# A change to a kernel

A Trainium2 kernel in Tile for eight cores. Each change is traced through the code before it is run; then its result is given, and at the end why.

## The inputs

From the reference program:

~~~python
kernel_name = 'mk_xattn_seq_d1_seqx_r2_015b94'
~~~

The reference program's inputs, by name, type and shape, before any split over the cores:

~~~text
x: bfloat16 [2, 2048, 640]
ctx_2048: bfloat16 [2, 77, 1024]
L0_xattn_Wq: bfloat16 [640, 640]
L0_xattn_Wk: bfloat16 [640, 1024]
L0_xattn_Wv: bfloat16 [640, 1024]
L0_xattn_Wk_ip: bfloat16 [640, 1024]
L0_xattn_Wv_ip: bfloat16 [640, 1024]
L0_xattn_Wo: bfloat16 [640, 640]
L0_xattn_bo: bfloat16 [640]
~~~

## The kernel

This version passes the check below.

~~~python
import math
from concourse import mybir, bass
from concourse.libnrt import PhysicalAddress, get_dma_mask_from_physical, logical_to_physical_core_id
E = mybir.EngineType
BF = mybir.dt.bfloat16
F32 = mybir.dt.float32
AF = mybir.ActivationFunctionType
ALU = mybir.AluOpType
L = 77
H = 20
D = 32
C = 640
CC = 1024
NCH = 4
MW = 5 * 33
ORD = (0, 1, 4, 2, 3)
POS = {t: i for i, t in enumerate(ORD)}
def input_shard_spec():
    quarter = (("core_b", "hbm"), None)
    return {
        "x": ("core_a", ("core_b", "hbm"), None),
        "ctx_2048": ("core_a", None, None),
        "L0_xattn_Wk": quarter,
        "L0_xattn_Wv": quarter,
        "L0_xattn_Wq": quarter,
        "L0_xattn_Wo": quarter,
    }
def _phys(arm, r):
    return logical_to_physical_core_id(r, arm.node_id_4, trn_type="TRN2")
def kernel(tc, ins, outs):
    nc = tc.nc
    x, ctx = ins["x"], ins["ctx_2048"]
    wk, wv, wq, wo, bo = (ins["L0_xattn_" + n] for n in ("Wk", "Wv", "Wq", "Wo", "bo"))
    out = outs[0]
    scale = 1.0 / math.sqrt(D)
    with tc.sbuf_pool(name="const", bufs=1) as cp, tc.psum_pool(name="pmisc", bufs=4) as pm, \
            tc.psum_pool(name="psc", bufs=1) as psc, tc.sbuf_pool(name="work", bufs=2) as wp, \
            tc.manual_schedule(engines={E.PE, E.Activation, E.DVE, E.Pool}):
        ctx_sb = cp.tile([L, CC], BF, name="ctx_sb")
        wk_sb, wv_sb = (cp.tile([80, 2, CC], BF, name=f"{n}_sb") for n in ("wk", "wv"))
        wq_sb, wo_sb = (cp.tile([80, 2, C], BF, name=f"{n}_sb") for n in ("wq", "wo"))
        x_sb = [cp.tile([128, C], BF, name=f"x_sb{c}") for c in range(NCH)]
        bo_sb = cp.tile([128, C], BF, name="bo_sb")
        xb = [cp.tile([128, C], F32, name=f"xb{c}") for c in range(NCH)]
        def wload(eng, dst, src):
            return eng.dma_start(out=dst[:], in_=src[:, :].rearrange("(j p) c -> p j c", p=80))
        def xload(c, eng=nc.sync):
            return eng.dma_start(out=x_sb[c][:], in_=x[0, 128 * c:128 * c + 128, :])
        wload(nc.sync, wq_sb, wq)
        xload(0, nc.scalar)
        nc.sync.dma_start(out=ctx_sb[:], in_=ctx[0, :, :])
        wload(nc.scalar, wk_sb, wk)
        wload(nc.sync, wv_sb, wv)
        nc.scalar.preload_act_table(AF.Exp)
        late = [wload(nc.sync, wo_sb, wo)] + [xload(c) for c in range(1, NCH)] + [
            nc.sync.dma_start(out=bo_sb[:], in_=bo[:].partition_broadcast(128))]
        warm = cp.tile([128, 128], BF, name="warm")
        nc.vector.memset(warm[:], 0.0)
        ident = cp.tile([128, 128], BF, name="ident")
        nc.gpsimd.memset(ident[:], 0.0)
        nc.gpsimd.affine_select(out=ident[:], in_=ident[:], pattern=[[-1, 128]], compare_op=ALU.not_equal,
                                fill=1.0, base=0, channel_multiplier=1)
        msg = cp.tile([L, MW], BF, name="msg")
        nc.vector.memset(msg[:], 1.0)
        wqm = cp.tile([128, 5, 160], BF, name="wqm")
        wom = cp.tile([128, 5, 160], BF, name="wom")
        kv = cp.tile([L, 4, MW], BF, name="kv")
        wqT = cp.tile([128, 4, 5, 160], BF, name="wqT")
        woT = cp.tile([128, 4, 5, 160], BF, name="woT")
        wq4 = cp.tile([128, 5, 128], BF, name="wq4")
        ctxT = cp.tile([128, 8, L], BF, name="ctxT")
        wkvT = cp.tile([128, 8, 2, 160], BF, name="wkvT")
        mka = cp.tile([128, L], BF, name="mka")
        mkb = cp.tile([32, L], BF, name="mkb")
        kT = cp.tile([128, 4, L], BF, name="kT")
        kT4 = cp.tile([128, L], BF, name="kT4")
        xT = [cp.tile([128, 5, 128], BF, name=f"xT{c}") for c in range(NCH)]
        every = [[cp.tile([128, 8, 320], BF, name=f"every{c}_{n}") for n in range(2)] for c in range(NCH)]
        V, S = nc.vector.tensor_copy, nc.scalar.copy
        pw = psc.tile([128, 512], F32, tag="s", name="pw")
        for i in range(24):
            nc.tensor.matmul(pw[:, 0:128], lhsT=warm[:], rhs=warm[:], start=True, stop=True)
        def wtrans(src, dst):
            r = []
            for ks, cpy in (((0, 1), V), ((2, 3), S), ((4,), V)):
                pt = pm.tile([128, 2, 160], BF, tag="m", name="pt_w")
                for k in ks:
                    for j in range(2):
                        nc.tensor.transpose(pt[:, k - ks[0], 80 * j:80 * j + 80], src[:, j, 128 * k:128 * k + 128],
                                            ident[:80, :80])
                r.append(cpy(dst[:, ks[0]:ks[-1] + 1], pt[:, 0:len(ks)]))
            return r
        def dummy(n):
            for i in range(n):
                nc.tensor.matmul(pw[:, 0:128], lhsT=warm[:], rhs=warm[:], start=True, stop=True)
        def xtrans(c, cpy):
            pt = pm.tile([128, 5, 128], BF, tag="m", name="pt_x")
            for k in range(5):
                nc.tensor.transpose(pt[:, k, :], x_sb[c][:, 128 * k:128 * k + 128], ident[:])
            cpy(xT[c][:], pt[:])
        ev = wtrans(wq_sb, wqm)
        def after(ld, i):
            tc.add_manual_dep(ld.ins, i.ins.name, mybir.DependencyInfo(
                mybir.DependencyClass.Sync, mybir.DependencyReason.DATA), reason="behind an exchange")
        for ld in late[:2]:
            after(ld, ev[1])
            after(ld, ev[2])
        xtrans(0, V)
        dummy(2)
        pt = pm.tile([128, 8, 80], BF, tag="m", name="pt_ctx")
        for k in range(8):
            nc.tensor.transpose(pt[:, k, 0:L], ctx_sb[:, 128 * k:128 * k + 128], ident[:L, :L])
        V(ctxT[:], pt[:, :, 0:L])
        for w, src in enumerate((wk_sb, wv_sb)):
            for i in range(4):
                pt = pm.tile([128, 2, 160], BF, tag="m", name="pt_wkv")
                for k in range(2):
                    for j in range(2):
                        nc.tensor.transpose(pt[:, k, 80 * j:80 * j + 80],
                                            src[:, j, 256 * i + 128 * k:256 * i + 128 * k + 128], ident[:80, :80])
                (S if i % 2 else V)(wkvT[:, 2 * i:2 * i + 2, w], pt[:])
        pk = pm.tile([128, 2, 80], F32, tag="m", name="pk")
        for k in range(8):
            nc.tensor.matmul(pk[:, 0, 0:L], lhsT=wkvT[:, k, 0, 0:128], rhs=ctxT[:, k, :], start=(k == 0), stop=(k == 7))
        for k in range(8):
            nc.tensor.matmul(pk[0:32, 1, 0:L], lhsT=wkvT[:, k, 0, 128:160], rhs=ctxT[:, k, :],
                             start=(k == 0), stop=(k == 7))
        S(mka[:], pk[:, 0, 0:L])
        S(mkb[:], pk[0:32, 1, 0:L])
        pv = pm.tile([L, 160], F32, tag="m", name="pv")
        for k in range(8):
            nc.tensor.matmul(pv[:], lhsT=ctxT[:, k, :], rhs=wkvT[:, k, 1], start=(k == 0), stop=(k == 7))
        ev = V(msg[:].rearrange("p (t e) -> p t e", e=33)[:, :, 0:32], pv[:].rearrange("p (t e) -> p t e", e=32))
        for ld in late[2:]:
            after(ld, ev)
        wtrans(wo_sb, wom)
        def flat(t):
            return t.rearrange("p k n -> p (k n)")
        with tc.collective(replica_groups=[list(range(8))], stream="w",
                           shared_outs=[kv[:], kT[:], kT4[:], wqT[:], woT[:]], sems=4) as cc:
            calls = [[(15, flat(wqm[:]), lambda q: flat(wqT[:, q]))],
                     [(7, mka[:], lambda q: kT[:, q, :]), (8, mkb[:], lambda q: kT4[32 * q:32 * q + 32, :])],
                     [(15, msg[:], lambda q: kv[:, q, :])],
                     [(15, flat(wom[:]), lambda q: flat(woT[:, q]))]]
            for arm in tc.SwitchCoreId([E.Pool], n=512):
                q = arm.logical % 4
                for i, moves in enumerate(calls):
                    ts = []
                    for j in range(4):
                        pa = PhysicalAddress.from_phys(_phys(arm, arm.logical - q + j))
                        ts += [bass.RemoteDMATransfer(
                            dma_engine_mask=m << (4 * ((j - q) % 4)), srcs=[s],
                            dsts=[bass.Dst(d(q), rid=pa.rid, pnc=pa.pnc, write_sem=cc.sems[i].sem)])
                            for m, s, d in moves]
                    cc.remote_dma_fused(ts)
            cc.wait_inc(cc.sems[0], 16, acquire=[wqT[:]])
            cc.wait_inc(cc.sems[1], 16, acquire=[kT[:], kT4[:]])
            cc.wait_inc(cc.sems[2], 16, acquire=[kv[:]])
            for c in range(NCH):
                nc.gpsimd.tensor_tensor(xb[c][:], x_sb[c][:], bo_sb[:], ALU.add)
            cc.wait_inc(cc.sems[3], 16, acquire=[woT[:]])
        V(wq4[:].rearrange("p k (q d) -> p q k d", q=4), wqT[:, :, :, 128:160])
        qTs = {}
        pqs = {}
        def q(c, *tiles):
            for i in tiles:
                i0, i1 = (0, 3) if i < 3 else (3, 5)
                if i == 0:
                    qTs[c] = wp.tile([128, 5, 128], BF, name="qT")
                if i == i0:
                    pqs[c] = pm.tile([128, 3, 128], F32, tag="m", name="pq")
                T = ORD[i]
                for k in range(5):
                    nc.tensor.matmul(pqs[c][:, i - i0, :], lhsT=wq4[:, k, :] if T == 4 else wqT[:, T, k, 0:128],
                                     rhs=xT[c][:, k, :], start=(k == 0), stop=(k == 4))
                if i == i1 - 1:
                    V(qTs[c][:, i0:i1], pqs[c][:, 0:i1 - i0])
        pTs = {}
        ats = {}
        def scores(c, i0, i1):
            if i0 == 0:
                pTs[c] = wp.tile([L, 5, 4, 128], BF, name="pT")
            st = psc.tile([128, 4, 512], F32, tag="s", name="st")
            for i in range(i0, i1):
                for g in range(4):
                    nc.tensor.matmul(st[0:L, g, 128 * (i - i0):128 * (i - i0) + 128],
                                     lhsT=(kT4[32 * g:32 * g + 32, :] if ORD[i] == 4 else
                                           kT[32 * g:32 * g + 32, ORD[i], :]), rhs=qTs[c][32 * g:32 * g + 32, i, :],
                                     start=True, stop=True)
            n = i1 - i0
            nc.scalar.activation(pTs[c][:, i0:i1].rearrange("p t q n -> p q t n"),
                                 st[0:L, :, 0:128 * n].rearrange("p q (t n) -> p q t n", n=128),
                                 AF.Exp, scale=scale)
        def av(c, b):
            if b == 0:
                ats[c] = wp.tile([128, 2, 10, 32], BF, name="at")
            pa = pm.tile([128, 10, 33], F32, tag="m", name="pa")
            for i in range(10):
                h = 10 * b + i
                q, t = h // 5, h % 5
                T, g = (q, t) if t < 4 else (4, q)
                nc.tensor.matmul(pa[:, i, :], lhsT=pTs[c][:, POS[T], g, :],
                                 rhs=kv[:, q, 33 * t:33 * t + 33], start=True, stop=True)
            rs = wp.tile([128, 10, 1], F32, name="rs")
            nc.vector.reciprocal(rs[:], pa[:, :, 32:33])
            nc.vector.tensor_tensor(ats[c][:, b], pa[:, :, 0:32], rs[:].to_broadcast([128, 10, 32]), ALU.mult)
        aTs = {}
        def atrans(c, k0, k1, cpy=V):
            atf = ats[c][:].rearrange("p b h d -> p (b h d)")
            if k0 == 0:
                aTs[c] = wp.tile([128, 5, 128], BF, name="aT")
            pt = pm.tile([128, 5, 128], BF, tag="m", name="pt_a")
            for k in range(k0, k1):
                nc.tensor.transpose(pt[:, k, :], atf[:, 128 * k:128 * k + 128], ident[:])
            cpy(aTs[c][:, k0:k1], pt[:, k0:k1])
        pos = {}
        def oproj(c, n, k0=0, k1=5):
            if k0 == 0:
                pos[c, n] = pm.tile([128, 2, 160], F32, tag="m", name="po")
            po = pos[c, n]
            for k in range(k0, k1):
                nc.tensor.matmul(po[:], lhsT=aTs[c][:, k, :], rhs=woT[:, 2 * n:2 * n + 2, k, :],
                                 start=(k == 0), stop=(k == 4))
            if k1 == 5:
                nc.vector.tensor_tensor(every[c][n][:, 0], po[:].rearrange("p a b -> p (a b)"),
                                        xb[c][:, 320 * n:320 * n + 320], ALU.add)
        def s_a(c):
            scores(c, 0, 3)
        def s_b(c):
            scores(c, 3, 5)
        q(0, 0, 1, 2, 3), xtrans(1, S), s_a(0)
        q(0, 4), q(1, 0, 1, 2), s_b(0), av(0, 0), q(1, 3, 4), av(0, 1)
        s_a(1), xtrans(2, V), atrans(0, 0, 5), q(2, 0, 1), oproj(0, 0), s_b(1), oproj(0, 1), av(1, 0), av(1, 1)
        q(2, 2), s_a(2), atrans(1, 0, 5), xtrans(3, S), q(2, 3, 4), s_b(2), oproj(1, 0), q(3, 0, 1, 2)
        av(2, 0), av(2, 1), s_a(3), oproj(1, 1), atrans(2, 0, 5), q(3, 3, 4), s_b(3), oproj(2, 0)
        av(3, 0), av(3, 1), oproj(2, 1), atrans(3, 0, 2, S), atrans(3, 2, 5, S)
        oproj(3, 0, 0, 2), oproj(3, 1, 0, 2), oproj(3, 0, 2, 5), oproj(3, 1, 2, 5)
        outv = out[:, :, :].flatten().rearrange("(r c p n f) -> c n p r f", r=8, c=NCH, p=128, n=2)
        pieces = [(c, n) for c in range(NCH) for n in range(2)]
        with tc.collective(replica_groups=[list(range(8))], shared_outs=[e[:, 1:8] for ev in every for e in ev],
                           sems=16) as cc:
            def sem(c, n, far):
                return cc.sems[4 * c + 2 * n + far]
            for arm in tc.SwitchCoreId([E.Pool, E.SP], n=512):
                rank = arm.logical % 8
                root = _phys(arm, arm.logical - rank)
                pa = PhysicalAddress.from_phys(root)
                if rank:
                    mask = get_dma_mask_from_physical(int(arm) % 128, root)
                    for c, n in pieces:
                        cc.remote_dma(every[c][n][:, rank, :], every[c][n][:, 0, :], remote_sem=sem(c, n, rank // 4),
                                      pid=pa.pnc, routing_id=pa.rid, dma_engine_mask=mask)
                else:
                    inc = [bin(get_dma_mask_from_physical(_phys(arm, arm.logical + r), root)).count("1")
                           for r in range(1, 8)]
                    cc.wait_entry_barrier(synchronizes=[e[:, 1:8] for ev in every for e in ev])
                    for c, n in pieces:
                        for far, (r0, r1) in enumerate(((0, 4), (4, 8))):
                            a0 = max(r0, 1)
                            cc.wait_inc(sem(c, n, far), sum(inc[a0 - 1:r1 - 1]), acquire=[every[c][n][:, a0:r1]])
                            nc.sync.dma_start(out=outv[c, n, :, r0:r1], in_=every[c][n][:, r0:r1])
~~~

## The check

Each version is built for the chip and then run in the instruction-level simulator with its race detector on. The run must end, and the outputs must be finite and agree with the reference within bounds. A version can fail by a data race, a semaphore race, a deadlock, NaN or inf, wrong values, a read of memory that it has not written, or a refusal by the build. The simulator fills memory that was never written with NaN and refuses most reads of bytes that still belong to an earlier tile. Tile gives a tile its slot at its first write; tiles of one tag take their slots in the order in which the code first writes them, while other ready work may be reordered; a deadlock over slots is found when the kernel is built.

## Change 1, to the kernel above

~~~diff
--- before.py
+++ after.py
@@ -13,8 +13,9 @@
 CC = 1024
 NCH = 4
 MW = 5 * 33
-ORD = (0, 1, 4, 2, 3)
-POS = {t: i for i, t in enumerate(ORD)}
+def _slot(T, g):
+    b = (T + g) % 5
+    return b, T - (T > (b + 1) % 5)
 def input_shard_spec():
     quarter = (("core_b", "hbm"), None)
     return {
@@ -22,7 +23,6 @@
         "ctx_2048": ("core_a", None, None),
         "L0_xattn_Wk": quarter,
         "L0_xattn_Wv": quarter,
-        "L0_xattn_Wq": quarter,
         "L0_xattn_Wo": quarter,
     }
 def _phys(arm, r):
@@ -33,12 +33,13 @@
     wk, wv, wq, wo, bo = (ins["L0_xattn_" + n] for n in ("Wk", "Wv", "Wq", "Wo", "bo"))
     out = outs[0]
     scale = 1.0 / math.sqrt(D)
-    with tc.sbuf_pool(name="const", bufs=1) as cp, tc.psum_pool(name="pmisc", bufs=4) as pm, \
+    with tc.sbuf_pool(name="const", bufs=1) as cp, tc.psum_pool(name="pmisc", bufs=3) as pm, \
             tc.psum_pool(name="psc", bufs=1) as psc, tc.sbuf_pool(name="work", bufs=2) as wp, \
             tc.manual_schedule(engines={E.PE, E.Activation, E.DVE, E.Pool}):
         ctx_sb = cp.tile([L, CC], BF, name="ctx_sb")
         wk_sb, wv_sb = (cp.tile([80, 2, CC], BF, name=f"{n}_sb") for n in ("wk", "wv"))
-        wq_sb, wo_sb = (cp.tile([80, 2, C], BF, name=f"{n}_sb") for n in ("wq", "wo"))
+        wo_sb = cp.tile([80, 2, C], BF, name="wo_sb")
+        wq_sb = [cp.tile([128, C], BF, name=f"wq_sb{t}") for t in range(5)]
         x_sb = [cp.tile([128, C], BF, name=f"x_sb{c}") for c in range(NCH)]
         bo_sb = cp.tile([128, C], BF, name="bo_sb")
         xb = [cp.tile([128, C], F32, name=f"xb{c}") for c in range(NCH)]
@@ -46,10 +47,17 @@
             return eng.dma_start(out=dst[:], in_=src[:, :].rearrange("(j p) c -> p j c", p=80))
         def xload(c, eng=nc.sync):
             return eng.dma_start(out=x_sb[c][:], in_=x[0, 128 * c:128 * c + 128, :])
-        wload(nc.sync, wq_sb, wq)
-        xload(0, nc.scalar)
+        def wqload(t):
+            if t < 4:
+                (nc.sync if t % 2 else nc.scalar).dma_start(out=wq_sb[t][:], in_=wq[160 * t:160 * t + 128, :])
+            else:
+                for g in range(4):
+                    (nc.sync if g % 2 else nc.scalar).dma_start(out=wq_sb[4][32 * g:32 * g + 32, :],
+                                                                in_=wq[160 * g + 128:160 * g + 160, :])
         nc.sync.dma_start(out=ctx_sb[:], in_=ctx[0, :, :])
         wload(nc.scalar, wk_sb, wk)
+        xload(0)
+        wqload(0), wqload(1), wqload(4), wqload(2), wqload(3)
         wload(nc.sync, wv_sb, wv)
         nc.scalar.preload_act_table(AF.Exp)
         late = [wload(nc.sync, wo_sb, wo)] + [xload(c) for c in range(1, NCH)] + [
@@ -62,12 +70,10 @@
                                 fill=1.0, base=0, channel_multiplier=1)
         msg = cp.tile([L, MW], BF, name="msg")
         nc.vector.memset(msg[:], 1.0)
-        wqm = cp.tile([128, 5, 160], BF, name="wqm")
         wom = cp.tile([128, 5, 160], BF, name="wom")
         kv = cp.tile([L, 4, MW], BF, name="kv")
-        wqT = cp.tile([128, 4, 5, 160], BF, name="wqT")
+        wqT = cp.tile([128, 5, 5, 128], BF, name="wqT")
         woT = cp.tile([128, 4, 5, 160], BF, name="woT")
-        wq4 = cp.tile([128, 5, 128], BF, name="wq4")
         ctxT = cp.tile([128, 8, L], BF, name="ctxT")
         wkvT = cp.tile([128, 8, 2, 160], BF, name="wkvT")
         mka = cp.tile([128, L], BF, name="mka")
@@ -82,8 +88,8 @@
             nc.tensor.matmul(pw[:, 0:128], lhsT=warm[:], rhs=warm[:], start=True, stop=True)
         def wtrans(src, dst):
             r = []
-            for ks, cpy in (((0, 1), V), ((2, 3), S), ((4,), V)):
-                pt = pm.tile([128, 2, 160], BF, tag="m", name="pt_w")
+            for ks, cpy in (((0, 1, 2), V), ((3, 4), S)):
+                pt = pm.tile([128, 3, 160], BF, tag="m", name="pt_w")
                 for k in ks:
                     for j in range(2):
                         nc.tensor.transpose(pt[:, k - ks[0], 80 * j:80 * j + 80], src[:, j, 128 * k:128 * k + 128],
@@ -98,27 +104,48 @@
             for k in range(5):
                 nc.tensor.transpose(pt[:, k, :], x_sb[c][:, 128 * k:128 * k + 128], ident[:])
             cpy(xT[c][:], pt[:])
-        ev = wtrans(wq_sb, wqm)
         def after(ld, i):
             tc.add_manual_dep(ld.ins, i.ins.name, mybir.DependencyInfo(
                 mybir.DependencyClass.Sync, mybir.DependencyReason.DATA), reason="behind an exchange")
-        for ld in late[:2]:
-            after(ld, ev[1])
-            after(ld, ev[2])
-        xtrans(0, V)
-        dummy(2)
+        def kvtrans(w, src, i):
+            pt = pm.tile([128, 2, 160], BF, tag="m", name="pt_wkv")
+            for k in range(2):
+                for j in range(2):
+                    nc.tensor.transpose(pt[:, k, 80 * j:80 * j + 80],
+                                        src[:, j, 256 * i + 128 * k:256 * i + 128 * k + 128], ident[:80, :80])
+            (S if i % 2 else V)(wkvT[:, 2 * i:2 * i + 2, w], pt[:])
+        def wqtrans(T, cpy):
+            pt = pm.tile([128, 5, 128], BF, tag="m", name="pt_wq")
+            for k in range(5):
+                nc.tensor.transpose(pt[:, k, :], wq_sb[T][:, 128 * k:128 * k + 128], ident[:])
+            cpy(wqT[:, T], pt[:])
+        def flat(t):
+            return t.rearrange("p k n -> p (k n)")
+        def exchange(stream, shared, calls, acquires):
+            with tc.collective(replica_groups=[list(range(8))], stream=stream, shared_outs=shared,
+                               sems=len(calls)) as cc:
+                for arm in tc.SwitchCoreId([E.Pool], n=512):
+                    q = arm.logical % 4
+                    for i, moves in enumerate(calls):
+                        ts = []
+                        for j in range(4):
+                            pa = PhysicalAddress.from_phys(_phys(arm, arm.logical - q + j))
+                            ts += [bass.RemoteDMATransfer(
+                                dma_engine_mask=m << (4 * ((j - q) % 4)), srcs=[s],
+                                dsts=[bass.Dst(d(q), rid=pa.rid, pnc=pa.pnc, write_sem=cc.sems[i].sem)])
+                                for m, s, d in moves]
+                        cc.remote_dma_fused(ts)
+                for i, acq in enumerate(acquires):
+                    cc.wait_inc(cc.sems[i], 16, acquire=acq)
         pt = pm.tile([128, 8, 80], BF, tag="m", name="pt_ctx")
         for k in range(8):
             nc.tensor.transpose(pt[:, k, 0:L], ctx_sb[:, 128 * k:128 * k + 128], ident[:L, :L])
         V(ctxT[:], pt[:, :, 0:L])
-        for w, src in enumerate((wk_sb, wv_sb)):
-            for i in range(4):
-                pt = pm.tile([128, 2, 160], BF, tag="m", name="pt_wkv")
-                for k in range(2):
-                    for j in range(2):
-                        nc.tensor.transpose(pt[:, k, 80 * j:80 * j + 80],
-                                            src[:, j, 256 * i + 128 * k:256 * i + 128 * k + 128], ident[:80, :80])
-                (S if i % 2 else V)(wkvT[:, 2 * i:2 * i + 2, w], pt[:])
+        dummy(4)
+        for i in range(4):
+            kvtrans(0, wk_sb, i)
+        xtrans(0, V)
+        wqtrans(0, V)
         pk = pm.tile([128, 2, 80], F32, tag="m", name="pk")
         for k in range(8):
             nc.tensor.matmul(pk[:, 0, 0:L], lhsT=wkvT[:, k, 0, 0:128], rhs=ctxT[:, k, :], start=(k == 0), stop=(k == 7))
@@ -126,42 +153,13 @@
             nc.tensor.matmul(pk[0:32, 1, 0:L], lhsT=wkvT[:, k, 0, 128:160], rhs=ctxT[:, k, :],
                              start=(k == 0), stop=(k == 7))
         S(mka[:], pk[:, 0, 0:L])
-        S(mkb[:], pk[0:32, 1, 0:L])
-        pv = pm.tile([L, 160], F32, tag="m", name="pv")
-        for k in range(8):
-            nc.tensor.matmul(pv[:], lhsT=ctxT[:, k, :], rhs=wkvT[:, k, 1], start=(k == 0), stop=(k == 7))
-        ev = V(msg[:].rearrange("p (t e) -> p t e", e=33)[:, :, 0:32], pv[:].rearrange("p (t e) -> p t e", e=32))
-        for ld in late[2:]:
+        ev = S(mkb[:], pk[0:32, 1, 0:L])
+        for ld in late:
             after(ld, ev)
-        wtrans(wo_sb, wom)
-        def flat(t):
-            return t.rearrange("p k n -> p (k n)")
-        with tc.collective(replica_groups=[list(range(8))], stream="w",
-                           shared_outs=[kv[:], kT[:], kT4[:], wqT[:], woT[:]], sems=4) as cc:
-            calls = [[(15, flat(wqm[:]), lambda q: flat(wqT[:, q]))],
-                     [(7, mka[:], lambda q: kT[:, q, :]), (8, mkb[:], lambda q: kT4[32 * q:32 * q + 32, :])],
-                     [(15, msg[:], lambda q: kv[:, q, :])],
-                     [(15, flat(wom[:]), lambda q: flat(woT[:, q]))]]
-            for arm in tc.SwitchCoreId([E.Pool], n=512):
-                q = arm.logical % 4
-                for i, moves in enumerate(calls):
-                    ts = []
-                    for j in range(4):
-                        pa = PhysicalAddress.from_phys(_phys(arm, arm.logical - q + j))
-                        ts += [bass.RemoteDMATransfer(
-                            dma_engine_mask=m << (4 * ((j - q) % 4)), srcs=[s],
-                            dsts=[bass.Dst(d(q), rid=pa.rid, pnc=pa.pnc, write_sem=cc.sems[i].sem)])
-                            for m, s, d in moves]
-                    cc.remote_dma_fused(ts)
-            cc.wait_inc(cc.sems[0], 16, acquire=[wqT[:]])
-            cc.wait_inc(cc.sems[1], 16, acquire=[kT[:], kT4[:]])
-            cc.wait_inc(cc.sems[2], 16, acquire=[kv[:]])
-            for c in range(NCH):
-                nc.gpsimd.tensor_tensor(xb[c][:], x_sb[c][:], bo_sb[:], ALU.add)
-            cc.wait_inc(cc.sems[3], 16, acquire=[woT[:]])
-        V(wq4[:].rearrange("p k (q d) -> p q k d", q=4), wqT[:, :, :, 128:160])
-        qTs = {}
-        pqs = {}
+        exchange("k", [kT[:], kT4[:]],
+                 [[(7, mka[:], lambda q: kT[:, q, :]), (8, mkb[:], lambda q: kT4[32 * q:32 * q + 32, :])]],
+                 [[kT[:], kT4[:]]])
+        pqs, qTs = {}, {}
         def q(c, *tiles):
             for i in tiles:
                 i0, i1 = (0, 3) if i < 3 else (3, 5)
@@ -169,28 +167,24 @@
                     qTs[c] = wp.tile([128, 5, 128], BF, name="qT")
                 if i == i0:
                     pqs[c] = pm.tile([128, 3, 128], F32, tag="m", name="pq")
-                T = ORD[i]
                 for k in range(5):
-                    nc.tensor.matmul(pqs[c][:, i - i0, :], lhsT=wq4[:, k, :] if T == 4 else wqT[:, T, k, 0:128],
+                    nc.tensor.matmul(pqs[c][:, i - i0, :], lhsT=wqT[:, (0, 1, 4, 2, 3)[i], k, :],
                                      rhs=xT[c][:, k, :], start=(k == 0), stop=(k == 4))
                 if i == i1 - 1:
                     V(qTs[c][:, i0:i1], pqs[c][:, 0:i1 - i0])
         pTs = {}
         ats = {}
-        def scores(c, i0, i1):
-            if i0 == 0:
-                pTs[c] = wp.tile([L, 5, 4, 128], BF, name="pT")
-            st = psc.tile([128, 4, 512], F32, tag="s", name="st")
-            for i in range(i0, i1):
+        def scores(c):
+            pTs[c] = wp.tile([L, 5, 4, 128], BF, name="pT")
+            st = psc.tile([128, 5, 4, 128], F32, tag="s", name="st")
+            for i, T in enumerate((0, 1, 4, 2, 3)):
                 for g in range(4):
-                    nc.tensor.matmul(st[0:L, g, 128 * (i - i0):128 * (i - i0) + 128],
-                                     lhsT=(kT4[32 * g:32 * g + 32, :] if ORD[i] == 4 else
-                                           kT[32 * g:32 * g + 32, ORD[i], :]), rhs=qTs[c][32 * g:32 * g + 32, i, :],
-                                     start=True, stop=True)
-            n = i1 - i0
-            nc.scalar.activation(pTs[c][:, i0:i1].rearrange("p t q n -> p q t n"),
-                                 st[0:L, :, 0:128 * n].rearrange("p q (t n) -> p q t n", n=128),
-                                 AF.Exp, scale=scale)
+                    r = slice(32 * g, 32 * g + 32)
+                    b, sl = _slot(T, g)
+                    nc.tensor.matmul(st[0:L, b, sl, :], lhsT=kT4[r, :] if T == 4 else kT[r, T, :],
+                                     rhs=qTs[c][r, i, :], start=True, stop=True)
+            for b0, b1 in ((0, 3), (3, 5)):
+                nc.scalar.activation(pTs[c][:, b0:b1], st[0:L, b0:b1], AF.Exp, scale=scale)
         def av(c, b):
             if b == 0:
                 ats[c] = wp.tile([128, 2, 10, 32], BF, name="at")
@@ -199,7 +193,8 @@
                 h = 10 * b + i
                 q, t = h // 5, h % 5
                 T, g = (q, t) if t < 4 else (4, q)
-                nc.tensor.matmul(pa[:, i, :], lhsT=pTs[c][:, POS[T], g, :],
+                bk, sl = _slot(T, g)
+                nc.tensor.matmul(pa[:, i, :], lhsT=pTs[c][:, bk, sl, :],
                                  rhs=kv[:, q, 33 * t:33 * t + 33], start=True, stop=True)
             rs = wp.tile([128, 10, 1], F32, name="rs")
             nc.vector.reciprocal(rs[:], pa[:, :, 32:33])
@@ -224,16 +219,24 @@
             if k1 == 5:
                 nc.vector.tensor_tensor(every[c][n][:, 0], po[:].rearrange("p a b -> p (a b)"),
                                         xb[c][:, 320 * n:320 * n + 320], ALU.add)
-        def s_a(c):
-            scores(c, 0, 3)
-        def s_b(c):
-            scores(c, 3, 5)
-        q(0, 0, 1, 2, 3), xtrans(1, S), s_a(0)
-        q(0, 4), q(1, 0, 1, 2), s_b(0), av(0, 0), q(1, 3, 4), av(0, 1)
-        s_a(1), xtrans(2, V), atrans(0, 0, 5), q(2, 0, 1), oproj(0, 0), s_b(1), oproj(0, 1), av(1, 0), av(1, 1)
-        q(2, 2), s_a(2), atrans(1, 0, 5), xtrans(3, S), q(2, 3, 4), s_b(2), oproj(1, 0), q(3, 0, 1, 2)
-        av(2, 0), av(2, 1), s_a(3), oproj(1, 1), atrans(2, 0, 5), q(3, 3, 4), s_b(3), oproj(2, 0)
-        av(3, 0), av(3, 1), oproj(2, 1), atrans(3, 0, 2, S), atrans(3, 2, 5, S)
+        wqtrans(1, S), wqtrans(4, V), q(0, 0), wqtrans(2, S), q(0, 1), wqtrans(3, V), q(0, 2, 3, 4)
+        wtrans(wo_sb, wom), kvtrans(1, wv_sb, 0), kvtrans(1, wv_sb, 1)
+        scores(0)
+        kvtrans(1, wv_sb, 2), kvtrans(1, wv_sb, 3), xtrans(1, V)
+        pv = pm.tile([L, 160], F32, tag="m", name="pv")
+        for k in range(8):
+            nc.tensor.matmul(pv[:], lhsT=ctxT[:, k, :], rhs=wkvT[:, k, 1], start=(k == 0), stop=(k == 7))
+        V(msg[:].rearrange("p (t e) -> p t e", e=33)[:, :, 0:32], pv[:].rearrange("p (t e) -> p t e", e=32))
+        exchange("v", [kv[:], woT[:]],
+                 [[(15, flat(wom[:]), lambda q: flat(woT[:, q]))], [(15, msg[:], lambda q: kv[:, q, :])]],
+                 [[woT[:]], [kv[:]]])
+        for c in range(NCH):
+            nc.gpsimd.tensor_tensor(xb[c][:], x_sb[c][:], bo_sb[:], ALU.add)
+        q(1, 0, 1, 2, 3, 4), av(0, 0), av(0, 1), scores(1)
+        xtrans(2, V), q(2, 0, 1), atrans(0, 0, 5), q(2, 2, 3), oproj(0, 0), av(1, 0), av(1, 1), q(2, 4), oproj(0, 1)
+        scores(2), xtrans(3, S), atrans(1, 0, 5), q(3, 0), oproj(1, 0), q(3, 1, 2, 3, 4), av(2, 0), av(2, 1), scores(3)
+        oproj(1, 1), atrans(2, 0, 5), oproj(2, 0), av(3, 0), av(3, 1), oproj(2, 1)
+        atrans(3, 0, 2, S), atrans(3, 2, 5, S)
         oproj(3, 0, 0, 2), oproj(3, 1, 0, 2), oproj(3, 0, 2, 5), oproj(3, 1, 2, 5)
         outv = out[:, :, :].flatten().rearrange("(r c p n f) -> c n p r f", r=8, c=NCH, p=128, n=2)
         pieces = [(c, n) for c in range(NCH) for n in range(2)]
~~~

### Trace

1. Hunks in order.
- `ORD`/`POS` become `_slot(T, g)`, which picks a bank and a quarter of a bank in `st`.
- The Wq shard entry goes, so every core holds the full Wq.
- `pmisc` goes from 4 buffers to 3.
- `wq_sb` becomes five [128, 640] tiles filled by `wqload`; loads are reordered.
- `wqm` and `wq4` go; `wqT` becomes [128, 5, 5, 128].
- `wtrans` uses [128, 3, 160] tiles in two groups.
- `kvtrans`, `wqtrans` and `exchange` are new; the exchange of five buffers on stream "w" becomes "k" (one semaphore) and "v" (two).
- `scores` fills five banks in one tile, followed by two exps; `av` reads through `_slot`.
- The PE program is reordered.

2. PSUM space. The largest `m` tiles are `pq` at 3·128·4 = 1536 B, `pa` at 1320 B and `pt_x` at 1280 B, so one bank each and three in all. `st` is 5·4·128·4 = 10240 B, exactly five banks. 3 + 5 = 8 banks of 2 KiB, which is the whole of PSUM and fits. `pw` shares tag "s", and its last write is in `dummy(4)`, before `scores(0)`.

3. Is `_slot` one to one? In bank b the T values are b, b−1, b−2, b−3 mod 5, so (b+1)%5 is missing. `T - (T > (b + 1) % 5)` ranks the rest 0..3. For b=0, T=1 is missing, and T=0,2,3,4 give 0,1,2,3. For b=4, T=0 is missing, and T=1..4 give 0..3. All 20 quarters are written once, so neither exp meets unwritten bytes. `av` uses the same function on the same (T, g). The values agree.

4. Wq layout. `wq[160 * t:160 * t + 128, :]` holds the first four heads of quarter t. The four 32-row pieces `160g+128..160g+160` land at partitions 32g, the order in which the old `wq4` put (q d). `wqtrans` gives `wqT[:, T, k, :]` = 128 columns of block T. In `q`, `(0, 1, 4, 2, 3)[i]` matches the `enumerate` in `scores`. First reads: T=0 is copied before `pk`; T=1 and T=4 before `q(0, 0)`; T=2 before `q(0, 1)`; T=3 before `q(0, 2, 3, 4)`. Every block is written before its use.

5. Exchanges. In "k", each sender's masks 7 and 8 give 3 + 1 engines; four senders make 16, matching `wait_inc(cc.sems[i], 16`. In "v", mask 15 gives 4 × 4 = 16 on each of two semaphores, with `woT` acquired on the first and `kv` on the second, in the order of `calls`. Each semaphore has one kind of increment. The inner workings of `tc.collective` are not printed. The `xb` adds follow on Pool, and their readers in `oproj` come later.

6. Could the exchanges form a cycle? Pool waits in "k" for `mka`, `mkb`, which come from `kvtrans(0, ...)` and `pk`, before any use of `kT`. PE stops at `scores(0)` until "k" ends. `msg` then comes after `scores(0)`, and "v" after `msg`. The late loads wait on `S(mkb)`, which needs none of them: x chunk 0, Wq, Wk, Wv and ctx are outside `late`. No cycle appears.

7. Does three buffers deadlock? The tightest place is `q(2, 2, 3), oproj(0, 0), av(1, 0), av(1, 1), q(2, 4)`. The second `pq` stays open while one `po` and two `pa` pass. `po` takes a slot, `pa` another, and the second `pa` needs one of those two back. DVE frees `po` by its add, needing `xb` and no later PE work. Slots come from a free pool, so the open `pq` does not block. Earlier, `q(0, 0)` stays open across `wqtrans(2, S)` and `wqtrans(3, V)`, which take the slots of T=1 and T=4. At the end two `po` are open beside `pt_a`. No cycle.

8. Work tiles with two buffers. `pT` of chunk 2 needs `av(0, *)`, which precedes `scores(1)`; that of chunk 3 needs `av(1, *)`, before `scores(2)`. `qT` of chunk 2 needs `scores(0)`. `aT` of chunk 2 needs both `oproj(0, *)`. All lie earlier in PE order.

9. Now the banks of the score matmuls. Each has K = 32 at partitions 32g, so g is its row tile; the output is partitions 0..76, three quadrants. The old code wrote `st[0:L, g, ...]`, so each row tile had its own bank. The new banks, by (T+g)%5 in issue order, are:
- T=0: 0, 1, 2, 3.
- T=1: 1, 2, 3, 4.
- T=4: 4, 0, 1, 2.
- T=2: 2, 3, 4, 0.
- T=3: 3, 4, 0, 1.
Inside one T the four banks differ. Across T, is a bank shared by overlapping matmuls of different row tiles?

10. T=1, g=3 writes bank 4, and the very next matmul, T=4, g=0, writes bank 4 from row tile 0. The same happens with T=4, g=3 (bank 2) and T=2, g=0 (bank 2). T=4, g=0 waits only for its own row tile, last used by T=1, g=0, which started about three issue gaps before T=1, g=3. The Trainium skill's tensor engine page says that matmuls on distinct row groups run concurrently, with starts about 4 ns apart, against over 50 ns for 128 columns. So the two writes overlap in one bank and the same quadrants.

11. Does anything order them? Both are TensorE instructions, and Tile gives a pair on that engine queue order only, enough except across row tiles, with no semaphore. The Trainium skill's PSUM page says that different row tiles may not access one bank at the same time, that software must synchronise them, and that such writes raise a collision. `start=True` on each changes nothing here. Disjoint columns do not help, since the conflict is by bank and quadrant. Whether the race detector watches two writes of one engine is not shown by the printed lines.

12. Exps against PE. The first reads banks 0..2 after T=3, g=3 (bank 1); the second reads 3 and 4. The next `st` waits for both, since the tag has one buffer. `st[0:L, b0:b1]` and `pTs[c][:, b0:b1]` have equal shapes, at most 1536 elements. That side closes.

13. Weighing. Layout, counts, slots and space close. The one fault is the mix of row tiles per bank, first met at T=1, g=3 against T=4, g=0 in `scores(0)`. It is expected to show as a PSUM bank conflict, which is a race, before any value is compared. The doubt is whether the simulator sees conflicts inside one engine; if not, the version would be expected to pass. The forecast leans to the race.

Verdict before the run: it fails with a data race (chance of passing: 42 in 100).

### Result

The version failed with a data race.

~~~text
concourse.bass_interp.WorkerRaceCondition: Worker process crashed during simulation: 1 (exit code 1), 5 (exit code 1), 6 (exit code 1), 7 (exit code 1), 8 (exit code 1)
Worker 1 raised bass_rust.PsumBankConflict: PSUM bank conflict (core 0): PE WRITE(st_873) and the earlier PE WRITE(st_873) both use PSUM bank 4, partitions 0-31, and nothing orders them: the earlier instruction is PE instruction #286 and engine PE is only synchronized with PE instructions through #258. PSUM collision: two Tensor Engine matmuls from different row tiles (stationary operands at SBUF partitions 32 and 0, tiling mode 32x128) write the same PSUM bank quadrant (partitions 0-76 and 0-76) without ordering. The PE array runs different row tiles of one tiling mode concurrently; on trn2 t [cut]
Prior Instruction I-875 :  PE Matmult out=[dt.float32@st_873_set+512:[[2560, 77], [1, 128]]] in=[dt.bfloat16@qT_802_set+20480:[[640, 32], [1, 128]], dt.bfloat16@kT_161_set+9856:[[308, 32], [1, 77]]] start_tensor_calc=True stop_tensor_calc=True tile_size=(32, 128) tile_position=(32, 0) ldweights=False  layer=timed_kernel
Current Instruction I-878 :  PE Matmult out=[dt.float32@st_873_set+640:[[2560, 77], [1, 128]]] in=[dt.bfloat16@qT_802_set+128:[[640, 32], [1, 128]], dt.bfloat16@kT_161_set+77:[[308, 32], [1, 77]]] start_tensor_calc=True stop_tensor_calc=True tile_size=(32, 128) tile_position=(0, 0) ldweights=False  layer=timed_kernel
Prior Instruction Traceback:
File "kernel.py", line 224, in kernel
scores(0)
File "kernel.py", line 184, in scores
nc.tensor.matmul(st[0:L, b, sl, :], lhsT=kT4[r, :] if T == 4 else kT[r, T, :],
~~~

## Trying a fix

Steps 10 and 11 found this fault. The reported pair is earlier: `st`+512, T=0, g=1 at SBUF partition 32, and `st`+640, T=1, g=0 at partition 0. Both have `_slot` bank 1, likely PSUM bank 4 behind `pmisc`. Each bank needs one row tile.

~~~diff
--- before.py
+++ after.py
@@ -15,6 +15,5 @@
 MW = 5 * 33
 def _slot(T, g):
-    b = (T + g) % 5
-    return b, T - (T > (b + 1) % 5)
+    return (4, g) if T == 4 else (g, T)
 def input_shard_spec():
     quarter = (("core_b", "hbm"), None)
@@ -81,4 +80,6 @@
         kT = cp.tile([128, 4, L], BF, name="kT")
         kT4 = cp.tile([128, L], BF, name="kT4")
+        kT4m = cp.tile([128, 4, L], BF, name="kT4m")
+        nc.vector.memset(kT4m[:], 0.0)
         xT = [cp.tile([128, 5, 128], BF, name=f"xT{c}") for c in range(NCH)]
         every = [[cp.tile([128, 8, 320], BF, name=f"every{c}_{n}") for n in range(2)] for c in range(NCH)]
@@ -180,7 +181,7 @@
             for i, T in enumerate((0, 1, 4, 2, 3)):
                 for g in range(4):
-                    r = slice(32 * g, 32 * g + 32)
+                    r = slice(0, 128) if T == 4 else slice(32 * g, 32 * g + 32)
                     b, sl = _slot(T, g)
-                    nc.tensor.matmul(st[0:L, b, sl, :], lhsT=kT4[r, :] if T == 4 else kT[r, T, :],
+                    nc.tensor.matmul(st[0:L, b, sl, :], lhsT=kT4m[:, g, :] if T == 4 else kT[r, T, :],
                                      rhs=qTs[c][r, i, :], start=True, stop=True)
             for b0, b1 in ((0, 3), (3, 5)):
@@ -222,4 +223,6 @@
         wqtrans(1, S), wqtrans(4, V), q(0, 0), wqtrans(2, S), q(0, 1), wqtrans(3, V), q(0, 2, 3, 4)
         wtrans(wo_sb, wom), kvtrans(1, wv_sb, 0), kvtrans(1, wv_sb, 1)
+        for g in range(4):
+            V(kT4m[32 * g:32 * g + 32, g, :], kT4[32 * g:32 * g + 32, :])
         scores(0)
         kvtrans(1, wv_sb, 2), kvtrans(1, wv_sb, 3), xtrans(1, V)
~~~

Banks 0 to 3 of `st` now belong to row tile g alone. Bank 4 takes only T=4, through 128-row matmuls whose zeroed `kT4m` rows cancel the other heads. All 20 quarters stay filled, `av` follows `_slot`, and PSUM stays at eight banks. The new DVE copies wait for exchange "k", whose inputs come earlier, so no cycle arises. The remaining risk is a fault in the exchanges or the reordered program that the first race hid. Chance of passing: 85 in 100.

The patched version passed the check.

The run confirms that the new layout clears the conflict and that values and exchanges agree; the patched version was not run on a chip. It cures the fault: `st` banks 0 to 3 each serve one row tile, and the last bank takes 128-row matmuls. "Each bank needs one row tile" is stricter than the rule: different row tiles may share a bank and quadrant if their writes are ordered. It gives up the rotating `_slot` layout and the concurrency of the four T=4 matmuls, and puts four DVE copies between exchange "k" and `scores(0)`. No hunk was tested alone.

## Why change 1 failed

The deciding rule is on the Trainium skill's PSUM page, and the message repeats it: different row tiles may not write one bank and quadrant at the same time, and software must order them. The passing kernel's `st[0:L, g, ...]` gave every row tile its own bank.

On silicon the same writes would be expected to collide (not run): the page measured error 1004 from four fp32 columns per matmul, and these write 128.

The trace in hindsight. The forecast was right, and by the true cause: steps 9 to 11 decided it, with the bank lists and the queue-order-only rule. Step 13 is false where it says "first met at T=1, g=3 against T=4, g=0". By the lists of step 9, T=0, g=1 and T=1, g=0 already share a bank of the tile, three instructions apart. Step 10 looked at adjacent matmuls and passed over this pair. Step 11 left open whether the checker watches two writes of one engine; the message settles that it does.

To carry over. When a change remaps the PSUM outputs of matmuls with 32-row operands, list bank against row tile across the whole loop, not only neighbouring issues: queue order does not separate different row tiles writing one bank and quadrant.
